# Two attention layers with FP4 feed-forward and top-2 mixture of experts

A Trainium2 kernel in raw Bass, and a series of changes to it. Each change is traced through the code, then its result is given.

SP loads inputs and most weights (Pool loads the FP4 ones), passes the split q and k through a DRAM scratch to build bf16 stacks, and stores the output of each of 8 batches. PE runs all matmuls and transposes into three rotating `ring` banks, two `sums` banks and two `mx` banks. ACT does the exponentials, Silu and many PSUM copies, DVE does normalisation, FP4 rounding, maxima, routing and accumulation, and Pool makes `rstd`, the residual sums and the third bf16 part. Seven turns run in a `Fori` and the eighth is written out; each turn of the loop also prepares layer 0 of the next batch. Semaphores order the engines: `Ring.at` gives each use of the `ring` and `sums` banks its bank and that bank's number of earlier uses, which `ring_full`, `ring_free` and `acc_free` are compared with.

## The kernel

This version passes the check below.

~~~python
import concourse.bass as bass
from concourse import mybir
from concourse.alu_op_type import AluOpType as ALU
from contextlib import ExitStack
FP32 = mybir.dt.float32
BF16 = mybir.dt.bfloat16
I32 = mybir.dt.int32
U32 = mybir.dt.uint32
ACT = mybir.ActivationFunctionType
AX = mybir.AxisListType
P = 128
B, T = 8, 512
NT = T // P
NH, HD = 16, 8
NP = 3
SK = NP * NP * HD
SKM = SK + 2
VW = HD + 1
HG = 4
NG = NH // HG
F0 = 352
FC = [(0, 128), (128, 128), (256, 96)]
QB = 16
NE, FE = 9, 512
EC = FE // P
EPS = 1e-5
SCALE = 1.0 / float(HD) ** 0.5
NRING, NACC, NMX, NE_SLOTS = 3, 2, 2, 4
class Ring:
    def __init__(self, banks, ahead, turn, last):
        self.banks = banks
        self.uses = {"ahead": ahead, "turn": turn, "last": last}
        self.index = {part: {name: n for n, name in enumerate(names)} for part, names in self.uses.items()}
    def count(self, part, bank, until=None):
        n = len(self.uses[part]) if until is None else until
        return len(range(bank, n, self.banks))
    def at(self, part, it, name):
        n = self.index[part][name]
        bank = n % self.banks
        before = self.count(part, bank, n)
        if part != "ahead":
            before = it * self.count("turn", bank) + (self.count("ahead", bank) + before)
        return bank, before
def ring_uses():
    def norm0():
        return ["xT0"]
    def qkv0():
        return ["q0", "k0", "v0"]
    def attend(l):
        return [("S", l, n) for n in range(NH * NT)] + [("oT", l, t) for t in range(NT)] + [("aT", l), ("out", l)]
    def turn(last):
        r = attend(0) + ["xT1", "q1", "k1", "v1", "r1", "lg"]
        for e in range(NE):
            if e == NE - 1:
                r += ["m1"]
            r += [("H", e, c) for c in range(EC)]
            if e == 1:
                r += ["wT"]
            if not last:
                r += {0: norm0(), 1: qkv0() + ["xqT"], 2: ffn_up(0) + ffn_up(1), 3: ffn_up(2) + ffn_up(3),
                      5: ["hT0", "hT1", "hT2"], 6: ["down"]}.get(e, [])
        r += attend(1)
        if not last:
            r += ["m0"]
        return r
    def ffn_up(t):
        return [("gate", t), ("up", t)]
    ahead = ["wg", "wu", "wd"] + norm0() + qkv0() + ["xqT"]
    for t in range(NT):
        ahead += ffn_up(t)
    ahead += ["hT0", "hT1", "hT2", "down", "m0"]
    acc = [("pv", 0, g) for g in range(NG)] + ["mb"] + [("o", e) for e in range(NE)] + [("pv", 1, g) for g in range(NG)]
    return Ring(NRING, ahead, turn(False), turn(True)), Ring(NACC, [], acc, acc)
def two_layers(nc, x, w_qkv, w_out0, b_out0, w_gate, w_up, w_down, wqT, wkT, wvT, woT, bq, bk, bv, bo,
               wr1, br1, wr2, br2, w1, b1, w2, b2, scratch, out):
    ring, accs = ring_uses()
    ctx = ExitStack()
    with ctx:
        def sb(name, shape, dt=FP32):
            return ctx.enter_context(nc.sbuf_tensor(name, shape, dt))
        def sem(name):
            return ctx.enter_context(nc.semaphore(name))
        ident = sb("ident", [P, P])
        wqkv_sb = sb("wqkv_sb", [P, 3 * P])
        wo_sb = [sb("wo0_sb", [P, P]), sb("wo1_sb", [P, P])]
        bo_sb = [sb("bo0_sb", [P, P]), sb("bo1_sb", [P, P])]
        wq1_sb, wk1_sb, wv1_sb = sb("wq1_sb", [P, P]), sb("wk1_sb", [P, P]), sb("wv1_sb", [P, P])
        bqk_sb = sb("bqk_sb", [P, 2])
        bv_sb = sb("bv_sb", [P, NT, P])
        wr1_sb, br1_sb = sb("wr1_sb", [P, 32]), sb("br1_sb", [32, 1])
        wr2_sb, br2_sb = sb("wr2_sb", [32, 8]), sb("br2_sb", [P, 8])
        w1_sb = sb("w1_sb", [P, NE, FE])
        b1_sb = sb("b1_sb", [P, NE * EC])
        w2_sb = sb("w2_sb", [P, NE, EC, P])
        b2_sb = sb("b2_sb", [NE, P])
        wgT, wuT = sb("wgT", [P, F0]), sb("wuT", [P, F0])
        wdT = sb("wdT", [P, 3, P])
        iota8 = sb("iota8", [P, 8])
        minus_half = sb("minus_half", [P, NT])
        x_sb = sb("x_sb", [P, NT, P])
        xn = sb("xn", [P, NT, P])
        xnT = [sb("xnT0", [P, T]), sb("xnT1", [P, T])]
        stats = sb("stats", [P, NT, 6])
        mv = sb("mv", [P, NT, 2])
        veps, rstd = sb("veps", [P, NT]), sb("rstd", [P, NT])
        qk_f = sb("qk_f", [P, 2, T])
        parts = sb("parts", [P, NP, 2, T], BF16)
        vs = [sb("vs0", [P, NT, NH, VW]), sb("vs1", [P, NT, NH, VW])]
        qs = [sb("qs0", [P, NH, T], BF16), sb("qs1", [P, NH, T], BF16)]
        ks = [sb("ks0", [P, NH, T], BF16), sb("ks1", [P, NH, T], BF16)]
        nm = [sb("nm0", [P, NT, NH]), sb("nm1", [P, NT, NH])]
        nm_hl = sb("nm_hl", [NH, 2, T], BF16)
        ex = sb("ex", [P, NE_SLOTS, HG, T])
        work = sb("work", [P, 4 * T])
        pv_sb = work[:, :].rearrange("p (g t) -> p g t", g=NG)
        h_sb = work[:, 0:NT * F0].rearrange("p (t f) -> p t f", t=NT)
        rden = sb("rden", [P, NT, NH])
        acc0, x1, macc = sb("acc0", [P, NT, P]), sb("x1", [P, NT, P]), sb("macc", [P, NT, P])
        sg = sb("sg", [P, 2, F0])
        hqT = sb("hqT", [P, 3, T])
        attT = hqT[:, 0, :]
        xq = sb("xq", [P, NT, P])
        att = xq
        xqT = sb("xqT", [P, T])
        binade = sb("binade", [P, 6 * P + F0])
        NQ = (6 * P + F0) // QB
        amax, qsc, qrs = sb("amax", [P, NQ]), sb("qsc", [P, NQ]), sb("qrs", [P, NQ])
        r1_sb = sb("r1_sb", [32, T])
        lg, lsort, le = sb("lg", [P, NT, 8]), sb("lsort", [P, NT, 8]), sb("le", [P, NT, 8])
        lidx, lidxf = sb("lidx", [P, NT, 8], U32), sb("lidxf", [P, NT, 8])
        gsum, gpair, e2, tg = sb("gsum", [P, NT]), sb("gpair", [P, NT, 2]), sb("e2", [P, NT]), sb("tg", [P, NT, 2])
        wa, wb = sb("wa", [P, NT, 8]), sb("wb", [P, NT, 8])
        w9 = sb("w9", [P, NT, NE])
        w9T = r1_sb[0:NE, :]
        rb = [ctx.enter_context(nc.psum_tensor(f"ring{i}", [P, 512], FP32)) for i in range(NRING)]
        ab = [ctx.enter_context(nc.psum_tensor(f"sums{i}", [P, 512], FP32)) for i in range(NACC)]
        mb = [ctx.enter_context(nc.psum_tensor(f"mx{i}", [P, 512], FP32)) for i in range(NMX)]
        ring_full = [sem(f"ring_full{i}") for i in range(NRING)]
        ring_free = [sem(f"ring_free{i}") for i in range(NRING)]
        acc_free = [sem(f"acc_free{i}") for i in range(NACC)]
        weights_in, fp4_in = sem("weights_in"), sem("fp4_in")
        consts_set, vec_set = sem("consts_set"), sem("vec_set")
        fp4_done = sem("fp4_done")
        x_in, x_used = sem("x_in"), sem("x_used")
        var_ready, rstd_ready = sem("var_ready"), sem("rstd_ready")
        xn_ready = sem("xn_ready")
        res_ready = sem("res_ready")
        qk_split, p3_ready = sem("qk_split"), sem("p3_ready")
        scratch_out = sem("scratch_out")
        stack_in = [sem("stack_in0"), sem("stack_in1")]
        mx_full, mx_free = sem("mx_full"), sem("mx_free")
        nm_row_in = [sem("nm_row_in0"), sem("nm_row_in1")]
        pv_done = sem("pv_done")
        xq_ready, h_ready = sem("xq_ready"), sem("h_ready")
        lgd_ready, le_ready, gd_ready, e2_ready = sem("lgd_ready"), sem("le_ready"), sem("gd_ready"), sem("e2_ready")
        w9_ready = sem("w9_ready")
        mb_done, o_done = sem("mb_done"), sem("o_done")
        macc_free = sem("macc_free")
        N_WEIGHT_DMAS, N_FP4_DMAS, N_STACK = 21, 7, 2 * NP * NP
        def wait(eng, s, value):
            if type(value) is not int or value > 0:
                eng.wait_ge(s, value)
        def nth(l, b):
            return b * 2 + (l + 1)
        def read_out(eng, part, it, name):
            bank, before = ring.at(part, it, name)
            eng.wait_ge(ring_free[bank], before + 1)
        block = ctx.enter_context(nc.Block())
        x_rows, out_rows = x.rearrange("b t c -> (b t) c"), out.rearrange("b t c -> (b t) c")
        @block.sync
        def _(sp):
            for dst, src in [(x_sb[:, :, :], None), (wqkv_sb[:, :], w_qkv), (wo_sb[0][:, :], w_out0), (wo_sb[1][:, :], woT),
                             (bo_sb[0][:, :], b_out0.partition_broadcast(P)),
                             (wq1_sb[:, :], wqT), (wk1_sb[:, :], wkT), (wv1_sb[:, :], wvT),
                             (bqk_sb[:, 0:1], bq.rearrange("(p a) -> p a", a=1)),
                             (bqk_sb[:, 1:2], bk.rearrange("(p a) -> p a", a=1)),
                             (bv_sb[:, 0, :], bv.partition_broadcast(P)), (bv_sb[:, 1, :], bv.partition_broadcast(P)),
                             (bv_sb[:, 2, :], bv.partition_broadcast(P)), (bv_sb[:, 3, :], bv.partition_broadcast(P)),
                             (wr1_sb[:, :], wr1), (br1_sb[:, :], br1.rearrange("(p a) -> p a", a=1)),
                             (wr2_sb[:, :], wr2), (br2_sb[:, :], br2.partition_broadcast(P)),
                             (w1_sb[:, :, :], w1), (b1_sb[:, :], b1),
                             (w2_sb[:, :, :, :], w2), (b2_sb[:, :], b2)]:
                if src is None:
                    sp.dma_start(dst, x[0].rearrange("(t p) c -> p t c", p=P)).then_inc(x_in, 16)
                else:
                    sp.dma_start(dst, src).then_inc(weights_in, 16)
            sp.dma_start(bo_sb[1][:, :], bo.partition_broadcast(P)).then_inc(macc_free, 16)
            registers = []
            def fixed(value):
                if type(value) is int:
                    return value
                register = sp.alloc_register(f"fixed{len(registers)}")
                registers.append(register)
                sp.reg_mov(register, value)
                return sp.snap(register)
            def x_values(b):
                return fixed(b), fixed(nth(0, b - 1)), fixed(b * T)
            def load_x(values):
                used, normed, row = values
                sp.wait_ge(x_used, used)
                sp.wait_ge(xn_ready, normed)
                sp.dma_start(x_sb[:, :, :], x_rows[bass.ds(row, T), :].rearrange("(t p) c -> p t c", p=P)).then_inc(x_in, 16)
            def stack_values(l, b):
                return fixed(nth(l, b)), fixed(nth(l, b) * 16)
            def load_stacks(l, values):
                split, stored = values
                sp.wait_ge(qk_split, split)
                sp.wait_ge(p3_ready, split)
                sp.dma_start(scratch[l].rearrange("i m p t -> p i m t"), parts[:, :, :, :]).then_inc(scratch_out, 16)
                sp.wait_ge(scratch_out, stored)
                for i in range(NP):
                    for j in range(NP):
                        r = (NP * i + j) * HD
                        sp.dma_start(qs[l][r:r + HD, :, :], scratch[l, i, 0].rearrange("(h d) t -> d h t", d=HD)).then_inc(stack_in[l], 16)
                        sp.dma_start(ks[l][r:r + HD, :, :], scratch[l, j, 1].rearrange("(h d) t -> d h t", d=HD)).then_inc(stack_in[l], 16)
            def read_out_values(part, it, name):
                bank, before = ring.at(part, it, name)
                return ring_free[bank], fixed(before + 1)
            def load_max_rows(l, values):
                sp.wait_ge(*values)
                for a in range(2):
                    sp.dma_start(qs[l][SK + a:SK + a + 1, :, :], nm_hl[:, a, :]).then_inc(nm_row_in[l], 16)
            def turn(it, part):
                last = part == "last"
                if not last:
                    next_x, stacks0 = x_values(it + 1), stack_values(0, it + 1)
                    rows0 = read_out_values(part, it, "m0")
                stacks1, rows1 = stack_values(1, it), read_out_values(part, it, "m1")
                out_written, out_row = read_out_values(part, it, ("out", 1)), fixed(it * T)
                if not last:
                    load_x(next_x)
                load_stacks(1, stacks1)
                if not last:
                    load_stacks(0, stacks0)
                load_max_rows(1, rows1)
                if not last:
                    load_max_rows(0, rows0)
                sp.wait_ge(*out_written)
                sp.dma_start(out_rows[bass.ds(out_row, T), :].rearrange("(t p) c -> p t c", p=P), macc[:, :, :]).then_inc(macc_free, 16)
            load_stacks(0, stack_values(0, 0))
            load_max_rows(0, read_out_values("ahead", 0, "m0"))
            with sp.Fori(0, B - 1) as it:
                turn(it, "turn")
            turn(B - 1, "last")
            sp.wait_ge(macc_free, 16 * B + 16)
        @block.gpsimd
        def _(pool):
            pool.memset(work[:, :], 0.0).then_inc(consts_set, 1)
            pool.wait_ge(consts_set, 1)
            for a, w in ((0, w_gate), (3, w_up)):
                for c, (f, n) in enumerate(FC):
                    pool.dma_start(work[0:n, (a + c) * P:(a + c + 1) * P], w[f:f + n, :]).then_inc(fp4_in, 16)
            pool.dma_start(work[:, 6 * P:6 * P + F0], w_down).then_inc(fp4_in, 16)
            pool.memset(ident[:, :], 0.0).then_inc(consts_set, 1)
            pool.wait_ge(consts_set, 2)
            pool.affine_select(out=ident[:, :], in_=ident[:, :], compare_op=ALU.not_equal, fill=1.0,
                               base=0, pattern=[[-1, P]], channel_multiplier=1).then_inc(consts_set, 1)
            pool.iota(iota8[:, :], pattern=[[1, 8]], base=0, channel_multiplier=0,
                      allow_small_or_imprecise_dtypes=True).then_inc(consts_set, 1)
            pool.memset(minus_half[:, :], -0.5).then_inc(consts_set, 1)
            pool.wait_ge(consts_set, 5)
            def norm(l, b):
                pool.wait_ge(var_ready, nth(l, b))
                pool.tensor_tensor(rstd[:, :], veps[:, :], minus_half[:, :], ALU.pow).then_inc(rstd_ready, 1)
                if l == 0:
                    for t in range(NT):
                        last = pool.tensor_tensor(acc0[:, t, :], x_sb[:, t, :], bo_sb[0][:, :], ALU.add)
                    last.then_inc(x_used, 1)
                else:
                    pool.wait_ge(macc_free, b * 16 + 16)
                    for t in range(NT):
                        last = pool.tensor_tensor(macc[:, t, :], x1[:, t, :], bo_sb[1][:, :], ALU.add)
                    last.then_inc(res_ready, 1)
            def third_part(l, b):
                pool.wait_ge(qk_split, nth(l, b))
                for m in range(2):
                    last = pool.tensor_tensor(parts[:, 2, m, :], qk_f[:, m, :], parts[:, 1, m, :], ALU.subtract)
                last.then_inc(p3_ready, 1)
            pool.wait_ge(weights_in, 16 * N_WEIGHT_DMAS)
            norm(0, 0)
            third_part(0, 0)
            with pool.Fori(0, B - 1) as it:
                norm(1, it)
                third_part(1, it)
                norm(0, it + 1)
                third_part(0, it + 1)
            norm(1, B - 1)
            third_part(1, B - 1)
        @block.scalar
        def _(act):
            def from_ring(part, it, name):
                bank, before = ring.at(part, it, name)
                act.wait_ge(ring_full[bank], before + 1)
                return rb[bank], ring_free[bank]
            def copy_out(part, it, name, dst, rows=P, width=T):
                bank, free = from_ring(part, it, name)
                act.copy(dst, bank[0:rows, 0:width]).then_inc(free, 1)
            def values0(part, it):
                bank, free = from_ring(part, it, "v0")
                act.copy(vs[0][:, :, :, 0:HD].rearrange("p t h d -> p (t h) d"),
                                bank[:, :].rearrange("p (n d) -> p n d", d=HD)).then_inc(free, 1)
            def gates(part, it, b, t):
                bank, free = from_ring(part, it, ("gate", t))
                if t >= 2:
                    read_out(act, part, it, ("up", t - 2))
                act.activation(sg[:, t % 2, :], bank[:, 0:F0], ACT.Silu).then_inc(free, 1)
            def attend(l, it, part):
                for n in range(NH * NT):
                    k = n // HG
                    if n % HG == 0:
                        if k >= NE_SLOTS:
                            act.wait_ge(pv_done, it * (2 * NG * NT) + (l * NG * NT + k - NE_SLOTS + 1))
                        elif k == 0 and l == 1:
                            act.wait_ge(o_done, it * NE + NE)
                    bank, free = from_ring(part, it, ("S", l, n))
                    act.activation(ex[:, k % NE_SLOTS, n % HG, :], bank[:, :], ACT.Exp, scale=SCALE).then_inc(free, 1)
                copy_out(part, it, ("aT", l), attT[:, :])
            def turn(it, part):
                last = part == "last"
                attend(0, it, part)
                copy_out(part, it, "xT1", xnT[1][:, :])
                bank, free = from_ring(part, it, "r1")
                act.activation(r1_sb[:, :], bank[0:32, :], ACT.Relu, bias=br1_sb[:, 0:1]).then_inc(free, 1)
                act.wait_ge(lgd_ready, it + 1)
                act.activation(le[:, :, :], le[:, :, :], ACT.Exp).then_inc(le_ready, 1)
                act.wait_ge(gd_ready, it + 1)
                act.activation(e2[:, :], e2[:, :], ACT.Exp, scale=0.5).then_inc(e2_ready, 1)
                for e in range(NE):
                    if e == 0:
                        act.wait_ge(pv_done, it * (2 * NG * NT) + NG * NT)
                    if e >= 2:
                        act.wait_ge(o_done, it * NE + (e - 1))
                    for c in range(EC):
                        bank, free = from_ring(part, it, ("H", e, c))
                        act.activation(ex[:, e % 2, c, :], bank[:, :], ACT.Silu, bias=b1_sb[:, e * EC + c:e * EC + c + 1]).then_inc(free, 1)
                    if e == 1:
                        copy_out(part, it, "wT", w9T[:, :], rows=NE)
                    if not last:
                        if e == 0:
                            copy_out(part, it, "xT0", xnT[0][:, :])
                        if e == 1:
                            values0(part, it)
                            copy_out(part, it, "xqT", xqT[:, :])
                        if e in (2, 3):
                            gates(part, it, it + 1, 2 * e - 4)
                            gates(part, it, it + 1, 2 * e - 3)
                        if e == 5:
                            ffn_hidden(part, it)
                attend(1, it, part)
            def ffn_hidden(part, it):
                for c, (f, n) in enumerate(FC):
                    copy_out(part, it, f"hT{c}", hqT[0:n, c, :], rows=n)
            for name, dst in (("wg", wgT), ("wu", wuT)):
                copy_out("ahead", 0, name, dst[:, :], width=F0)
            bank, free = from_ring("ahead", 0, "wd")
            act.copy(wdT[:, 0:2, :], bank[:, 0:2 * P].rearrange("p (c n) -> p c n", c=2))
            act.copy(wdT[0:FC[2][1], 2, :], bank[0:FC[2][1], 2 * P:3 * P]).then_inc(free, 1)
            copy_out("ahead", 0, "xT0", xnT[0][:, :])
            values0("ahead", 0)
            copy_out("ahead", 0, "xqT", xqT[:, :])
            for t in range(NT):
                gates("ahead", 0, 0, t)
            ffn_hidden("ahead", 0)
            act.wait_ge(weights_in, 16 * N_WEIGHT_DMAS)
            with act.Fori(0, B - 1) as it:
                turn(it, "turn")
            turn(B - 1, "last")
        @block.vector
        def _(dve):
            def from_ring(part, it, name):
                bank, before = ring.at(part, it, name)
                dve.wait_ge(ring_full[bank], before + 1)
                return rb[bank], ring_free[bank]
            def norm(l, b):
                src = x_sb if l == 0 else x1
                if l == 0:
                    dve.wait_ge(x_in, b * 16 + 16)
                for t in range(NT):
                    dve.bn_stats(stats[:, t, :], src[:, t, :])
                dve.drain()
                for t in range(NT):
                    dve.bn_aggr(mv[:, t, :], stats[:, t, :])
                dve.drain()
                dve.tensor_scalar(veps[:, :], mv[:, :, 1], EPS, None, ALU.add).then_inc(var_ready, 1)
                dve.wait_ge(rstd_ready, nth(l, b))
                for t in range(NT):
                    last = dve.tensor_scalar(xn[:, t, :], src[:, t, :], mv[:, t, 0:1], rstd[:, t:t + 1], ALU.subtract, ALU.mult)
                last.then_inc(xn_ready, 1)
            def split_qk(l, part, it, b):
                wait(dve, scratch_out, (nth(l, b) - 1) * 16)
                wait(dve, p3_ready, nth(l, b) - 1)
                for m, name in ((0, f"q{l}"), (1, f"k{l}")):
                    bank, free = from_ring(part, it, name)
                    if l == 0:
                        dve.tensor_copy(qk_f[:, m, :], bank[:, :]).then_inc(free, 1)
                    else:
                        dve.tensor_scalar(qk_f[:, m, :], bank[:, :], bqk_sb[:, m:m + 1], None, ALU.add).then_inc(free, 1)
                dve.drain()
                dve.tensor_copy(parts[:, 0, :, :], qk_f[:, :, :])
                dve.drain()
                dve.tensor_tensor(qk_f[:, :, :], qk_f[:, :, :], parts[:, 0, :, :], ALU.subtract)
                dve.drain()
                dve.tensor_copy(parts[:, 1, :, :], qk_f[:, :, :]).then_inc(qk_split, 1)
            def values1(part, it):
                bank, free = from_ring(part, it, "v1")
                dve.tensor_tensor(vs[1][:, :, :, 0:HD].rearrange("p t h d -> p (t h) d"),
                                         bank[:, :].rearrange("p (n d) -> p n d", d=HD),
                                         bv_sb[:, :, :].rearrange("p t (h d) -> p (t h) d", d=HD), ALU.add).then_inc(free, 1)
            def quantize(dst, src, n):
                nb = n // QB
                s3, d3 = src.rearrange("p (k q) -> p k q", q=QB), dst.rearrange("p (k q) -> p k q", q=QB)
                e2d = binade[:, 0:n]
                def each(a):
                    return a[:, 0:nb].unsqueeze(2).broadcast_to([P, nb, QB])
                dve.tensor_reduce(amax[:, 0:nb], s3, AX.X, ALU.max, apply_absolute_value=True)
                dve.drain()
                dve.tensor_scalar(qsc[:, 0:nb], amax[:, 0:nb], 1.0 / 6.0, 1e-12, ALU.mult, ALU.max)
                dve.drain()
                dve.reciprocal(qrs[:, 0:nb], qsc[:, 0:nb])
                dve.drain()
                dve.tensor_scalar(qrs[:, 0:nb], qrs[:, 0:nb], 1.0 - 2.0 ** -23, None, ALU.mult)
                dve.drain()
                dve.tensor_tensor(d3, s3, each(qrs), ALU.mult)
                dve.drain()
                dve.tensor_scalar(e2d.bitcast(I32), dst.bitcast(I32), 0x7F800000, None, ALU.bitwise_and)
                dve.drain()
                dve.tensor_scalar(e2d, e2d, 1.0, 1.5 * 2.0 ** 22, ALU.max, ALU.mult)
                dve.drain()
                dve.tensor_tensor(dst, dst, e2d, ALU.add)
                dve.drain()
                dve.tensor_tensor(dst, dst, e2d, ALU.subtract)
                dve.drain()
                return dve.tensor_tensor(d3, d3, each(qsc), ALU.mult)
            def quantize_x(b):
                dve.drain()
                quantize(xq[:, :, :].rearrange("p t c -> p (t c)"), xn[:, :, :].rearrange("p t c -> p (t c)"), T).then_inc(xq_ready, 1)
            def ffn_up(part, it, b, t):
                read_out(dve, part, it, ("gate", t))
                bank, free = from_ring(part, it, ("up", t))
                dve.tensor_tensor(h_sb[:, t, :], sg[:, t % 2, :], bank[:, 0:F0], ALU.mult).then_inc(free, 1)
                dve.drain()
                quantize(h_sb[:, t, :], h_sb[:, t, :], F0).then_inc(h_ready, 1)
            def ffn_down(part, it, b):
                bank, free = from_ring(part, it, "down")
                dve.wait_ge(x_used, b + 1)
                a = acc0[:, :, :].rearrange("p t c -> p (t c)")
                dve.tensor_tensor(a, a, bank[:, :], ALU.add).then_inc(free, 1)
            def maxima(l, b, h):
                for t in range(NT):
                    n = (nth(l, b) - 1) * (NH * NT) + (h * NT + t)
                    dve.wait_ge(mx_full, n + 1)
                    dve.tensor_reduce(nm[l][:, t, h:h + 1], mb[(h * NT + t) % NMX][:, :], AX.X, ALU.max, negate=True).then_inc(mx_free, 1)
            def max_rows(l, part, it, b):
                if l == 1:
                    dve.wait_ge(nm_row_in[0], b * 32 + 32)
                else:
                    wait(dve, nm_row_in[1], b * 32)
                bank, free = from_ring(part, it, f"m{l}")
                dve.tensor_copy(nm_hl[:, 0, :], bank[0:NH, :])
                dve.drain()
                dve.tensor_tensor(nm_hl[:, 1, :], bank[0:NH, :], nm_hl[:, 0, :], ALU.subtract).then_inc(free, 1)
            def sums_out(l, part, it, g):
                bank, before = accs.at(part, it, ("pv", l, g))
                dve.wait_ge(pv_done, it * (2 * NG * NT) + (l * NG * NT + (g + 1) * NT))
                dve.tensor_copy(pv_sb[:, g, :], ab[bank][:, :]).then_inc(acc_free[bank], 1)
            def attend(l, part, it):
                for k in range(NG * NT):
                    if l == 1 and part == "turn":
                        maxima(0, it + 1, k)
                    if k % NT == 0 and k > 0:
                        sums_out(l, part, it, k // NT - 1)
                sums_out(l, part, it, NG - 1)
                for t in range(NT):
                    bank, free = from_ring(part, it, ("oT", l, t))
                    heads = bank[:, :].rearrange("p (h c) -> p h c", c=32)
                    dve.reciprocal(rden[:, t, :], heads[:, :, HD])
                    dve.drain()
                    dve.tensor_tensor(att[:, t, :].rearrange("p (h d) -> p h d", d=HD), heads[:, :, 0:HD],
                                             rden[:, t, :].unsqueeze(2).broadcast_to([P, NH, HD]), ALU.mult).then_inc(free, 1)
                bank, free = from_ring(part, it, ("out", l))
                if l == 0:
                    dve.tensor_tensor(x1[:, :, :].rearrange("p t c -> p (t c)"), acc0[:, :, :].rearrange("p t c -> p (t c)"), bank[:, :], ALU.add).then_inc(free, 1)
                    dve.drain()
                else:
                    dve.tensor_tensor(macc[:, :, :].rearrange("p t c -> p (t c)"), macc[:, :, :].rearrange("p t c -> p (t c)"), bank[:, :], ALU.add).then_inc(free, 1)
            def router(part, it):
                bank, free = from_ring(part, it, "lg")
                dve.tensor_tensor(lg[:, :, :], bank[:, 0:NT * 8].rearrange("p (t e) -> p t e", e=8),
                                  br2_sb[:, :].unsqueeze(1).broadcast_to([P, NT, 8]), ALU.add).then_inc(free, 1)
                dve.drain()
                for t in range(NT):
                    dve.max(lsort[:, t, :], lg[:, t, :])
                dve.drain()
                dve.tensor_tensor(le[:, :, :], lsort[:, :, :], lsort[:, :, 0:1].broadcast_to([P, NT, 8]), ALU.subtract).then_inc(lgd_ready, 1)
                for t in range(NT):
                    dve.max_index(lidx[:, t, :], lsort[:, t, :], lg[:, t, :])
                dve.drain()
                dve.tensor_copy(lidxf[:, :, :], lidx[:, :, :])
                dve.wait_ge(le_ready, it + 1)
                dve.tensor_reduce(gsum[:, :], le[:, :, :], AX.X, ALU.add)
                dve.drain()
                dve.reciprocal(gsum[:, :], gsum[:, :])
                dve.drain()
                dve.tensor_tensor(gpair[:, :, :], le[:, :, 0:2], gsum[:, :].unsqueeze(2).broadcast_to([P, NT, 2]), ALU.mult)
                dve.drain()
                dve.tensor_tensor(e2[:, :], gpair[:, :, 1], gpair[:, :, 0], ALU.subtract).then_inc(gd_ready, 1)
                dve.wait_ge(e2_ready, it + 1)
                dve.tensor_scalar(tg[:, :, 1], e2[:, :], 1.0, None, ALU.add)
                dve.drain()
                dve.reciprocal(tg[:, :, 0], tg[:, :, 1])
                dve.drain()
                dve.tensor_tensor(tg[:, :, 1], tg[:, :, 0], e2[:, :], ALU.mult)
                dve.drain()
                for t in range(NT):
                    dve.tensor_scalar(wa[:, t, :], iota8[:, :], lidxf[:, t, 0:1], tg[:, t, 0:1], ALU.is_equal, ALU.mult)
                    dve.tensor_scalar(wb[:, t, :], iota8[:, :], lidxf[:, t, 1:2], tg[:, t, 1:2], ALU.is_equal, ALU.mult)
                dve.drain()
                dve.tensor_tensor(w9[:, :, 1:NE], wa[:, :, :], wb[:, :, :], ALU.add).then_inc(w9_ready, 1)
            def add_expert(part, it, e):
                bank, before = accs.at(part, it, ("o", e))
                dve.drain()
                dve.wait_ge(o_done, it * NE + (e + 1))
                for t in range(NT):
                    last = dve.scalar_tensor_tensor(macc[:, t, :], ab[bank][:, t * P:(t + 1) * P], w9[:, t, e:e + 1],
                                                    macc[:, t, :], ALU.mult, ALU.add)
                last.then_inc(acc_free[bank], 1)
            def turn(part, it):
                last = part == "last"
                attend(0, part, it)
                norm(1, it)
                split_qk(1, part, it, it)
                values1(part, it)
                router(part, it)
                if not last:
                    norm(0, it + 1)
                    quantize_x(it + 1)
                for e in range(NE):
                    if e == NE - 1:
                        max_rows(1, part, it, it)
                    if 4 <= e < 8:
                        for c in range(EC):
                            maxima(1, it, (e - 4) * EC + c)
                    if e == 1:
                        bank, before = accs.at(part, it, "mb")
                        dve.wait_ge(mb_done, it + 1)
                        dve.wait_ge(res_ready, it + 1)
                        m = macc[:, :, :].rearrange("p t c -> p (t c)")
                        dve.tensor_tensor(m, m, ab[bank][:, :], ALU.add).then_inc(acc_free[bank], 1)
                    if not last:
                        if e == 1:
                            split_qk(0, part, it, it + 1)
                        if e in (2, 3):
                            ffn_up(part, it, it + 1, 2 * e - 4)
                            ffn_up(part, it, it + 1, 2 * e - 3)
                        if e == 6:
                            ffn_down(part, it, it + 1)
                    if e >= 1:
                        add_expert(part, it, e - 1)
                add_expert(part, it, NE - 1)
                attend(1, part, it)
                if not last:
                    max_rows(0, part, it, it + 1)
            for l in range(2):
                dve.memset(ks[l][64:P, :, :], 1.0)
                dve.memset(vs[l][:, :, :, HD:VW], 1.0)
            for i in range(NACC):
                dve.memset(ab[i][:, :], 0.0).then_inc(acc_free[i], 1)
            dve.memset(w9[:, :, 0:1], 1.0).then_inc(vec_set, 1)
            dve.wait_ge(fp4_in, 16 * N_FP4_DMAS)
            dve.wait_ge(consts_set, 5)
            quantize(work[:, 0:6 * P + F0], work[:, 0:6 * P + F0], 6 * P + F0).then_inc(fp4_done, 1)
            dve.wait_ge(weights_in, 16 * N_WEIGHT_DMAS)
            norm(0, 0)
            split_qk(0, "ahead", 0, 0)
            quantize_x(0)
            read_out(dve, "ahead", 0, "wd")
            for t in range(NT):
                ffn_up("ahead", 0, 0, t)
            ffn_down("ahead", 0, 0)
            for h in range(NH):
                maxima(0, 0, h)
            max_rows(0, "ahead", 0, 0)
            with dve.Fori(0, B - 1) as it:
                turn("turn", it)
            turn("last", B - 1)
        @block.tensor
        def _(pe):
            def to_ring(part, it, name):
                bank, before = ring.at(part, it, name)
                wait(pe, ring_free[bank], before)
                return rb[bank], ring_full[bank]
            def transpose_tiles(part, it, name, src, cols=P):
                bank, full = to_ring(part, it, name)
                for t in range(NT):
                    last = pe.transpose(bank[0:cols, t * P:(t + 1) * P], src(t), ident[:, :])
                last.then_inc(full, 1)
            def product(part, it, name, lhsT, rhs, rows=P, width=T):
                bank, full = to_ring(part, it, name)
                pe.matmul(bank[0:rows, 0:width], lhsT, rhs, start=True, stop=True).then_inc(full, 1)
            def token_product(part, it, name, src, w, width=P):
                bank, full = to_ring(part, it, name)
                for t in range(NT):
                    last = pe.matmul(bank[:, t * width:(t + 1) * width], src[:, t * P:(t + 1) * P], w, start=True, stop=True)
                last.then_inc(full, 1)
            def norm0(part, it, b):
                pe.wait_ge(xn_ready, nth(0, b))
                transpose_tiles(part, it, "xT0", lambda t: xn[:, t, :])
            def qkv0(part, it, b):
                read_out(pe, part, it, "xT0")
                product(part, it, "q0", wqkv_sb[:, 0:P], xnT[0][:, :])
                product(part, it, "k0", wqkv_sb[:, P:2 * P], xnT[0][:, :])
                token_product(part, it, "v0", xnT[0], wqkv_sb[:, 2 * P:3 * P])
            def quantized_x(part, it, b):
                pe.wait_ge(xq_ready, b + 1)
                transpose_tiles(part, it, "xqT", lambda t: xq[:, t, :])
            def ffn_up(part, it, b, t):
                if t == 0:
                    read_out(pe, part, it, "xqT")
                product(part, it, ("gate", t), xqT[:, t * P:(t + 1) * P], wgT[:, :], width=F0)
                product(part, it, ("up", t), xqT[:, t * P:(t + 1) * P], wuT[:, :], width=F0)
            def ffn_hidden(part, it, b):
                pe.wait_ge(h_ready, b * NT + NT)
                for c, (f, n) in enumerate(FC):
                    transpose_tiles(part, it, f"hT{c}", lambda t: h_sb[:, t, f:f + n], cols=n)
            def ffn_down(part, it, b):
                read_out(pe, part, it, "hT2")
                bank, full = to_ring(part, it, "down")
                for t in range(NT):
                    for c, (f, n) in enumerate(FC):
                        last = pe.matmul(bank[:, t * P:(t + 1) * P], hqT[0:n, c, t * P:(t + 1) * P], wdT[0:n, c, :],
                                         start=c == 0, stop=c == len(FC) - 1)
                last.then_inc(full, 1)
            def maxima(l, b, h):
                if h == 0:
                    pe.wait_ge(stack_in[l], (b + 1) * (16 * N_STACK))
                for t in range(NT):
                    n = (nth(l, b) - 1) * (NH * NT) + (h * NT + t)
                    if type(n) is not int or n >= NMX:
                        pe.wait_ge(mx_free, n - (NMX - 1))
                    pe.matmul(mb[(h * NT + t) % NMX][:, :], qs[l][0:SK, h, t * P:(t + 1) * P], ks[l][0:SK, h, :],
                              start=True, stop=True).then_inc(mx_full, 1)
            def max_rows(l, part, it, b):
                bank, full = to_ring(part, it, f"m{l}")
                pe.wait_ge(mx_free, nth(l, b) * (NH * NT))
                for t in range(NT):
                    last = pe.transpose(bank[0:NH, t * P:(t + 1) * P], nm[l][:, t, :], ident[:, :])
                last.then_inc(full, 1)
            def weighted_sums(l, part, it, k):
                g, s = k // NT, k % NT
                bank, before = accs.at(part, it, ("pv", l, g))
                if s == 0:
                    pe.wait_ge(acc_free[bank], before + 1)
                read_out(pe, part, it, ("S", l, (k + 1) * HG - 1))
                for j in range(HG):
                    last = pe.matmul(ab[bank][32 * j:32 * j + VW, :], vs[l][:, s, HG * g + j, :], ex[:, k % NE_SLOTS, j, :],
                                     start=s == 0, stop=s == NT - 1, tile_position=(0, 32 * j))
                last.then_inc(pv_done, 1)
            def attend(l, part, it):
                pe.wait_ge(stack_in[l], (it + 1) * (16 * N_STACK))
                pe.wait_ge(nm_row_in[l], it * 32 + 32)
                if l == 1:
                    read_out(pe, part, it, "v1")
                for k in range(NG * NT):
                    g, s = k // NT, k % NT
                    for j in range(HG):
                        h = HG * g + j
                        bank, full = to_ring(part, it, ("S", l, k * HG + j))
                        pe.matmul(bank[:, :], ks[l][0:SKM, h, s * P:(s + 1) * P], qs[l][0:SKM, h, :], start=True, stop=True).then_inc(full, 1)
                        if l == 1 and part == "turn" and j == 0:
                            maxima(0, it + 1, k)
                    if k >= 1:
                        weighted_sums(l, part, it, k - 1)
                weighted_sums(l, part, it, NG * NT - 1)
                bank, before = accs.at(part, it, ("pv", l, NG - 1))
                pe.wait_ge(acc_free[bank], before + 2)
                for t in range(NT):
                    bank, full = to_ring(part, it, ("oT", l, t))
                    for g in range(NG):
                        last = pe.transpose(bank[:, g * P:(g + 1) * P], pv_sb[:, g, t * P:(t + 1) * P], ident[:, :])
                    last.then_inc(full, 1)
                read_out(pe, part, it, ("oT", l, NT - 1))
                transpose_tiles(part, it, ("aT", l), lambda t: att[:, t, :])
                read_out(pe, part, it, ("aT", l))
                token_product(part, it, ("out", l), attT, wo_sb[l][:, :])
            def expert_out(part, it, e):
                bank, before = accs.at(part, it, ("o", e))
                pe.wait_ge(acc_free[bank], before + 1)
                read_out(pe, part, it, ("H", e, EC - 1))
                for t in range(NT):
                    for c in range(EC):
                        last = pe.matmul(ab[bank][:, t * P:(t + 1) * P], ex[:, e % 2, c, t * P:(t + 1) * P], w2_sb[:, e, c, :],
                                         start=c == 0, stop=c == EC - 1)
                last.then_inc(o_done, 1)
            def turn(part, it):
                last_turn = part == "last"
                attend(0, part, it)
                pe.wait_ge(xn_ready, nth(1, it))
                transpose_tiles(part, it, "xT1", lambda t: xn[:, t, :])
                read_out(pe, part, it, "xT1")
                product(part, it, "q1", wq1_sb[:, :], xnT[1][:, :])
                product(part, it, "k1", wk1_sb[:, :], xnT[1][:, :])
                token_product(part, it, "v1", xnT[1], wv1_sb[:, :])
                product(part, it, "r1", wr1_sb[:, :], xnT[1][:, :], rows=32)
                read_out(pe, part, it, "r1")
                token_product(part, it, "lg", r1_sb, wr2_sb[:, :], width=8)
                for e in range(NE):
                    if e == NE - 1:
                        max_rows(1, part, it, it)
                    for c in range(EC):
                        product(part, it, ("H", e, c), w1_sb[:, e, c * P:(c + 1) * P], xnT[1][:, :])
                        if 4 <= e < 8:
                            maxima(1, it, (e - 4) * EC + c)
                    if e == 1:
                        pe.wait_ge(w9_ready, it + 1)
                        transpose_tiles(part, it, "wT", lambda t: w9[:, t, :], cols=NE)
                        bank, before = accs.at(part, it, "mb")
                        pe.wait_ge(acc_free[bank], before + 1)
                        read_out(pe, part, it, "wT")
                        for t in range(NT):
                            last = pe.matmul(ab[bank][:, t * P:(t + 1) * P], w9T[:, t * P:(t + 1) * P], b2_sb[:, :], start=True, stop=True)
                        last.then_inc(mb_done, 1)
                    if not last_turn:
                        if e == 0:
                            norm0(part, it, it + 1)
                        if e == 1:
                            qkv0(part, it, it + 1)
                            quantized_x(part, it, it + 1)
                        if e in (2, 3):
                            ffn_up(part, it, it + 1, 2 * e - 4)
                            ffn_up(part, it, it + 1, 2 * e - 3)
                        if e == 5:
                            ffn_hidden(part, it, it + 1)
                        if e == 6:
                            ffn_down(part, it, it + 1)
                    if e >= 1:
                        expert_out(part, it, e - 1)
                expert_out(part, it, NE - 1)
                attend(1, part, it)
                if not last_turn:
                    max_rows(0, part, it, it + 1)
            pe.wait_ge(consts_set, 5)
            pe.wait_ge(vec_set, 1)
            pe.wait_ge(fp4_done, 1)
            for name, a in (("wg", 0), ("wu", 3)):
                bank, full = to_ring("ahead", 0, name)
                for c, (f, n) in enumerate(FC):
                    last = pe.transpose(bank[:, f:f + n], work[0:n, (a + c) * P:(a + c + 1) * P], ident[0:n, 0:n])
                last.then_inc(full, 1)
            bank, full = to_ring("ahead", 0, "wd")
            for c, (f, n) in enumerate(FC):
                last = pe.transpose(bank[0:n, c * P:(c + 1) * P], work[:, 6 * P + f:6 * P + f + n], ident[:, :])
            last.then_inc(full, 1)
            pe.wait_ge(weights_in, 16 * N_WEIGHT_DMAS)
            norm0("ahead", 0, 0)
            qkv0("ahead", 0, 0)
            quantized_x("ahead", 0, 0)
            read_out(pe, "ahead", 0, "wd")
            for t in range(NT):
                ffn_up("ahead", 0, 0, t)
            ffn_hidden("ahead", 0, 0)
            ffn_down("ahead", 0, 0)
            for h in range(NH):
                maxima(0, 0, h)
            max_rows(0, "ahead", 0, 0)
            with pe.Fori(0, B - 1) as it:
                turn("turn", it)
            turn("last", B - 1)
def kernel(**inputs):
    import numpy as np
    import concourse.bacc as bacc
    from concourse.bass_utils import run_bass_kernel_spmd
    def a(name):
        return np.asarray(inputs[name])
    arrays = {
        "x": a("L0_attn_x"),
        "w_qkv": a("L0_attn_w_qkv"), "w_out0": a("L0_attn_w_out"), "b_out0": a("L0_attn_b_out"),
        "w_gate": a("L0_ffn_w_gate"), "w_up": a("L0_ffn_w_up"), "w_down": a("L0_ffn_w_down"),
        "wqT": a("L1_attn_Wq").T, "wkT": a("L1_attn_Wk").T, "wvT": a("L1_attn_Wv").T, "woT": a("L1_attn_Wo").T,
        "bq": a("L1_attn_bq"), "bk": a("L1_attn_bk"), "bv": a("L1_attn_bv"), "bo": a("L1_attn_bo"),
        "wr1": a("L1_ffn_Wr1"), "br1": a("L1_ffn_br1"), "wr2": a("L1_ffn_Wr2"), "br2": a("L1_ffn_br2"),
        "w1": np.concatenate([a("L1_ffn_Ws1")[None], a("L1_ffn_We1")]).transpose(1, 0, 2),
        "b1": np.concatenate([a("L1_ffn_bs1")[None], a("L1_ffn_be1")]).reshape(NE * EC, P).T,
        "w2": np.concatenate([a("L1_ffn_Ws2")[None], a("L1_ffn_We2")]).reshape(NE, EC, P, P).transpose(2, 0, 1, 3),
        "b2": np.concatenate([a("L1_ffn_bs2")[None], a("L1_ffn_be2")]),
    }
    arrays = {name: np.ascontiguousarray(v) for name, v in arrays.items()}
    nc = bacc.Bacc("TRN2", target_bir_lowering=False, num_devices=1)
    args = {name: nc.dram_tensor(name, v.shape, FP32, kind="ExternalInput").ap() for name, v in arrays.items()}
    scratch = nc.dram_tensor("scratch", (2, NP, 2, P, T), BF16, kind="Internal").ap()
    out = nc.dram_tensor("out", (B, T, P), FP32, kind="ExternalOutput").ap()
    two_layers(nc, **args, scratch=scratch, out=out)
    r = run_bass_kernel_spmd(nc, [arrays], core_ids=[0])
    return r.results[0]["out"]
~~~

## The check

Each version is built for the chip and then run in the instruction-level simulator with its race detector on. The run must end, and the outputs must be finite and agree with the reference within bounds. A version can fail by a data race (a PSUM bank conflict among them), a semaphore race, a deadlock, NaN or inf, wrong values, a read of memory that it has not written, or a refusal by the build. The simulator fills memory that was never written with NaN and refuses most reads of bytes that still belong to an earlier tile.

## Change 1, to the kernel above

~~~diff
--- before.py
+++ after.py
@@ -155,8 +155,8 @@
         lgd_ready, le_ready, gd_ready, e2_ready = sem("lgd_ready"), sem("le_ready"), sem("gd_ready"), sem("e2_ready")
         w9_ready = sem("w9_ready")
         mb_done, o_done = sem("mb_done"), sem("o_done")
-        macc_free = sem("macc_free")
-        N_WEIGHT_DMAS, N_FP4_DMAS, N_STACK = 21, 7, 2 * NP * NP
+        out_stored = sem("out_stored")
+        N_WEIGHT_DMAS, N_FP4_DMAS, N_STACK = 22, 7, 2 * NP * NP
         def wait(eng, s, value):
             if type(value) is not int or value > 0:
                 eng.wait_ge(s, value)
@@ -170,7 +170,7 @@
         @block.sync
         def _(sp):
             for dst, src in [(x_sb[:, :, :], None), (wqkv_sb[:, :], w_qkv), (wo_sb[0][:, :], w_out0), (wo_sb[1][:, :], woT),
-                             (bo_sb[0][:, :], b_out0.partition_broadcast(P)),
+                             (bo_sb[0][:, :], b_out0.partition_broadcast(P)), (bo_sb[1][:, :], bo.partition_broadcast(P)),
                              (wq1_sb[:, :], wqT), (wk1_sb[:, :], wkT), (wv1_sb[:, :], wvT),
                              (bqk_sb[:, 0:1], bq.rearrange("(p a) -> p a", a=1)),
                              (bqk_sb[:, 1:2], bk.rearrange("(p a) -> p a", a=1)),
@@ -184,7 +184,6 @@
                     sp.dma_start(dst, x[0].rearrange("(t p) c -> p t c", p=P)).then_inc(x_in, 16)
                 else:
                     sp.dma_start(dst, src).then_inc(weights_in, 16)
-            sp.dma_start(bo_sb[1][:, :], bo.partition_broadcast(P)).then_inc(macc_free, 16)
             registers = []
             def fixed(value):
                 if type(value) is int:
@@ -201,13 +200,16 @@
                 sp.wait_ge(xn_ready, normed)
                 sp.dma_start(x_sb[:, :, :], x_rows[bass.ds(row, T), :].rearrange("(t p) c -> p t c", p=P)).then_inc(x_in, 16)
             def stack_values(l, b):
-                return fixed(nth(l, b)), fixed(nth(l, b) * 16)
+                return (fixed(nth(l, b)), fixed(b * (16 * N_STACK)), fixed(nth(l, b) * 16),
+                        fixed(b * (2 * NG * NT) - (1 - l) * (NG * NT)))
             def load_stacks(l, values):
-                split, stored = values
+                split, stacked_before, stored, sums_before = values
                 sp.wait_ge(qk_split, split)
                 sp.wait_ge(p3_ready, split)
+                wait(sp, stack_in[l], stacked_before)
                 sp.dma_start(scratch[l].rearrange("i m p t -> p i m t"), parts[:, :, :, :]).then_inc(scratch_out, 16)
                 sp.wait_ge(scratch_out, stored)
+                wait(sp, pv_done, sums_before)
                 for i in range(NP):
                     for j in range(NP):
                         r = (NP * i + j) * HD
@@ -236,13 +238,13 @@
                 if not last:
                     load_max_rows(0, rows0)
                 sp.wait_ge(*out_written)
-                sp.dma_start(out_rows[bass.ds(out_row, T), :].rearrange("(t p) c -> p t c", p=P), macc[:, :, :]).then_inc(macc_free, 16)
+                sp.dma_start(out_rows[bass.ds(out_row, T), :].rearrange("(t p) c -> p t c", p=P), macc[:, :, :]).then_inc(out_stored, 16)
             load_stacks(0, stack_values(0, 0))
             load_max_rows(0, read_out_values("ahead", 0, "m0"))
             with sp.Fori(0, B - 1) as it:
                 turn(it, "turn")
             turn(B - 1, "last")
-            sp.wait_ge(macc_free, 16 * B + 16)
+            sp.wait_ge(out_stored, 16 * B)
         @block.gpsimd
         def _(pool):
             pool.memset(work[:, :], 0.0).then_inc(consts_set, 1)
@@ -267,7 +269,7 @@
                         last = pool.tensor_tensor(acc0[:, t, :], x_sb[:, t, :], bo_sb[0][:, :], ALU.add)
                     last.then_inc(x_used, 1)
                 else:
-                    pool.wait_ge(macc_free, b * 16 + 16)
+                    wait(pool, out_stored, b * 16)
                     for t in range(NT):
                         last = pool.tensor_tensor(macc[:, t, :], x1[:, t, :], bo_sb[1][:, :], ALU.add)
                     last.then_inc(res_ready, 1)
@@ -564,7 +566,7 @@
                 dve.memset(ks[l][64:P, :, :], 1.0)
                 dve.memset(vs[l][:, :, :, HD:VW], 1.0)
             for i in range(NACC):
-                dve.memset(ab[i][:, :], 0.0).then_inc(acc_free[i], 1)
+                dve.memset(ab[i][:, :], 0.0)
             dve.memset(w9[:, :, 0:1], 1.0).then_inc(vec_set, 1)
             dve.wait_ge(fp4_in, 16 * N_FP4_DMAS)
             dve.wait_ge(consts_set, 5)
@@ -649,7 +651,7 @@
                 g, s = k // NT, k % NT
                 bank, before = accs.at(part, it, ("pv", l, g))
                 if s == 0:
-                    pe.wait_ge(acc_free[bank], before + 1)
+                    wait(pe, acc_free[bank], before)
                 read_out(pe, part, it, ("S", l, (k + 1) * HG - 1))
                 for j in range(HG):
                     last = pe.matmul(ab[bank][32 * j:32 * j + VW, :], vs[l][:, s, HG * g + j, :], ex[:, k % NE_SLOTS, j, :],
@@ -672,7 +674,7 @@
                         weighted_sums(l, part, it, k - 1)
                 weighted_sums(l, part, it, NG * NT - 1)
                 bank, before = accs.at(part, it, ("pv", l, NG - 1))
-                pe.wait_ge(acc_free[bank], before + 2)
+                pe.wait_ge(acc_free[bank], before + 1)
                 for t in range(NT):
                     bank, full = to_ring(part, it, ("oT", l, t))
                     for g in range(NG):
@@ -684,7 +686,7 @@
                 token_product(part, it, ("out", l), attT, wo_sb[l][:, :])
             def expert_out(part, it, e):
                 bank, before = accs.at(part, it, ("o", e))
-                pe.wait_ge(acc_free[bank], before + 1)
+                wait(pe, acc_free[bank], before)
                 read_out(pe, part, it, ("H", e, EC - 1))
                 for t in range(NT):
                     for c in range(EC):
@@ -714,7 +716,7 @@
                         pe.wait_ge(w9_ready, it + 1)
                         transpose_tiles(part, it, "wT", lambda t: w9[:, t, :], cols=NE)
                         bank, before = accs.at(part, it, "mb")
-                        pe.wait_ge(acc_free[bank], before + 1)
+                        wait(pe, acc_free[bank], before)
                         read_out(pe, part, it, "wT")
                         for t in range(NT):
                             last = pe.matmul(ab[bank][:, t * P:(t + 1) * P], w9T[:, t * P:(t + 1) * P], b2_sb[:, :], start=True, stop=True)
~~~

The change moves the `bo` load under `weights_in`, renames `macc_free` to `out_stored`, drops the `acc_free` increments of the opening memsets with PE's thresholds lowered by one, and adds `stack_in` and `pv_done` waits to `load_stacks`. Two things are to be checked: whether the memsets of `ab` finish before PE first writes those banks, and whether each added `load_stacks` wait is reached without work queued behind it.

After the memsets of `ab`, DVE's queue holds the `w9` memset and `quantize(work[...])`, which drains between its steps and ends in `fp4_done`. PE awaits `fp4_done` before its first transpose. The Trainium skill's PSUM page states that a drain waits for the engine to go fully idle, so both memsets are finished by then. `acc_free` now starts at 0 and each of a bank's 9 reads per turn adds 1, so `before` means every earlier use has been read, and `before + 1` covers group 3's copy, which DVE has queued behind the other three.

`stack_in[l]` is awaited at b * 288; the b earlier calls issued 18 DMAs of 16 each, all ahead on SP. `pv_done` gains 16 per layer. Layer 1 awaits it * 32, the earlier turns' sums. Layer 0 awaits it * 32 + 16, adding this turn's `attend(0)`, whose stacks and maximum rows SP loaded one turn earlier, or before the loop for turn 0. Neither needs a later SP transfer, and -16 before the loop is skipped.

The list holds 22 weight loads, so Pool's wait for 352 covers `bo_sb[1]`; eight stores bring `out_stored` to 128.

Verdict: it passes the check.

Result: the version passed the check.

## Change 2, to the kernel above

~~~diff
--- before.py
+++ after.py
@@ -649,7 +649,7 @@
                 g, s = k // NT, k % NT
                 bank, before = accs.at(part, it, ("pv", l, g))
                 if s == 0:
-                    pe.wait_ge(acc_free[bank], before + 1)
+                    wait(pe, acc_free[bank], before)
                 read_out(pe, part, it, ("S", l, (k + 1) * HG - 1))
                 for j in range(HG):
                     last = pe.matmul(ab[bank][32 * j:32 * j + VW, :], vs[l][:, s, HG * g + j, :], ex[:, k % NE_SLOTS, j, :],
@@ -672,7 +672,7 @@
                         weighted_sums(l, part, it, k - 1)
                 weighted_sums(l, part, it, NG * NT - 1)
                 bank, before = accs.at(part, it, ("pv", l, NG - 1))
-                pe.wait_ge(acc_free[bank], before + 2)
+                pe.wait_ge(acc_free[bank], before + 1)
                 for t in range(NT):
                     bank, full = to_ring(part, it, ("oT", l, t))
                     for g in range(NG):
~~~

The change lowers by one the `acc_free` threshold that `weighted_sums` awaits at `s == 0` and the one that `attend` awaits before the `oT` transposes. Two things are to be checked: whether `weighted_sums` starts a group only after DVE has read the previous contents of `ab[bank]`, and whether the transposes read `pv_sb` only after the last `sums_out` has written it.

Layer 0's four groups take banks 0, 1, 0, 1, and the opening memset raises each `acc_free[i]` to 1. In turn 0, group 2 is bank 0's second use, so `before` is 1 and PE awaits `acc_free[0]` ≥ 1. The memset alone supplies that. The copy of group 0 in `sums_out`, `dve.tensor_copy(pv_sb[:, g, :], ab[bank][:, :])`, raises the count to 2, which PE does not await.

The other wait in `weighted_sums` ahead of that matmul is `read_out` of score 35 (k = 8), freed by ACT, as are the ring banks of the scores issued before it. ACT's `Exp` there awaits `pv_done` ≥ 5, which PE itself counts. Nothing on this path passes through DVE. PE may write `ab[0]` while DVE still reads it, and the Trainium skill's PSUM page says such accesses to one bank and quadrant are not arbitrated and collide.

Before the `oT` transposes, group 3 has `before` = 1 in bank 1 and PE awaits 2: the memset and group 1's copy. The copies of groups 2 and 3 into `pv_sb` are then unawaited, a second fault. PE gets there only after k = 15, so group 2's write is met first.

Verdict: it fails with a data race.

Result: the version failed with a data race.

~~~text
PsumBankConflict: PSUM bank conflict (core 0): PE WRITE(sums0) and the earlier DVE READ(sums0) both use PSUM bank 3, partitions 0-31, and nothing orders them: the earlier instruction is DVE instruction #157 and engine PE is only synchronized with DVE instructions through #156. Two engines may not access one 2048-byte PSUM bank within the same 32-partition quadrant at the same time, reads included and whether or not their bytes overlap (here partitions 0-127 on DVE and 0-8 on PE): the bank is one single-ported RAM per partition and the hardware does not arbitrate. On trn2 the NEFF runs to completion and NRT reports TRAINIUM_NC_ERROR_TYPE_PSUM_COLLISION (NRT_EXEC_COMPLETED_WITH_ERR, code 1004), a colliding read can return corrupted data and a colliding Activation or DVE write is mostly dropped; measured for every pairing of a PE write, an Activation read or write and a DVE read or write in one block, clean across quadrants and across banks. Order the two with a semaphore wait, or put them on different banks. (neuron-cc's scheduler fences such pairs, in a pass concourse does not run; Tile serializes the accesses to each PSUM bank.)
[cut]
~~~

## Change 3, to the kernel above

~~~diff
--- before.py
+++ after.py
@@ -310,7 +310,9 @@
                     if n % HG == 0:
                         if k >= NE_SLOTS:
                             act.wait_ge(pv_done, it * (2 * NG * NT) + (l * NG * NT + k - NE_SLOTS + 1))
-                        elif k == 0 and l == 1:
+                        elif k == 0 and l == 0:
+                            wait(act, pv_done, it * (2 * NG * NT))
+                        elif k == 0:
                             act.wait_ge(o_done, it * NE + NE)
                     bank, free = from_ring(part, it, ("S", l, n))
                     act.activation(ex[:, k % NE_SLOTS, n % HG, :], bank[:, :], ACT.Exp, scale=SCALE).then_inc(free, 1)
~~~

The change makes ACT wait, before the first `Exp` of layer 0 in each turn, for `pv_done` to reach `it * (2 * NG * NT)`, and keeps the `o_done` wait for layer 1. Two things are to be checked: whether PE can reach that `pv_done` count without this turn's `Exp` results, and whether every first write to an `ex` slot still follows the last read of its old contents.

PE increments `pv_done` once per `weighted_sums`: 16 per layer, 32 per turn. The awaited `it * (2 * NG * NT)` counts only the turns before this one, and is 0 in turn 0. ACT's preceding work is `copy_out(part, it, ("aT", l), attT[:, :])` for layer 1 of the previous turn. PE issued those transposes behind that layer's sixteenth sum, and the Trainium skill's TensorE page states that matmuls complete in program order. The count stands before ACT asks for it, and no `Exp` of this turn enters it.

For layer 0, k = 0 to 3 overwrite slots 0 to 3, last holding the previous layer 1's k = 12 to 15; it * 32 includes their reads. From k = 4 the wait of k - 3 sums into the layer covers the slot's old block.

For layer 1, slots 0 and 1 last held experts 8 and 7, and the branch `elif k == 0:` still awaits `o_done` ≥ it * 9 + 9. Slots 2 and 3 held layer 0's k = 14 and 15, whose reads ACT awaited at `e == 0` through it * 32 + 16. That wait also covers the writes of experts 0 and 1, and from `e == 2` the `o_done` wait covers expert e - 2. Every overwrite follows its reads.

Verdict: it passes the check.

Result: the version passed the check.

## Change 4, to the kernel above

~~~diff
--- before.py
+++ after.py
@@ -684,7 +684,7 @@
                 token_product(part, it, ("out", l), attT, wo_sb[l][:, :])
             def expert_out(part, it, e):
                 bank, before = accs.at(part, it, ("o", e))
-                pe.wait_ge(acc_free[bank], before + 1)
+                wait(pe, acc_free[bank], before)
                 read_out(pe, part, it, ("H", e, EC - 1))
                 for t in range(NT):
                     for c in range(EC):
@@ -714,7 +714,7 @@
                         pe.wait_ge(w9_ready, it + 1)
                         transpose_tiles(part, it, "wT", lambda t: w9[:, t, :], cols=NE)
                         bank, before = accs.at(part, it, "mb")
-                        pe.wait_ge(acc_free[bank], before + 1)
+                        wait(pe, acc_free[bank], before)
                         read_out(pe, part, it, "wT")
                         for t in range(NT):
                             last = pe.matmul(ab[bank][:, t * P:(t + 1) * P], w9T[:, t * P:(t + 1) * P], b2_sb[:, :], start=True, stop=True)
~~~

The change lowers by one the `acc_free` thresholds that PE awaits in `expert_out` and before the `mb` product. Two things are to be checked: whether the `mb` matmuls start only after `sums_out` has copied the earlier sums out of that bank, and whether `expert_out` writes `ab[bank]` only after DVE has added the bank's previous contents into `macc`.

The `mb` product uses bank 0, last filled by layer 0's group 2. Ahead of it stands `pe.wait_ge(w9_ready, it + 1)`. DVE raises `w9_ready` at the end of `router`, after all of `attend(0)`'s `sums_out` copies and many drains. Group 2's copy is therefore finished, whatever the `acc_free` threshold.

In `expert_out`, expert 1 takes bank 0 after `mb`, with `before` = it * 9 + 3. In the last turn that is 66. `acc_free[0]` holds 1 from the memset, 63 from seven turns and 2 from the copies of groups 0 and 2: already 66. DVE's add of `ab[bank]` into `macc` under `mb_done` would make it 67 and is not awaited. PE's remaining waits here are for expert hidden blocks and `wT`, freed by ACT. PE may write `ab[0]` while DVE reads the `mb` sums, a collision on one bank.

Earlier turns hide this: `xqT` reuses the ring bank of `q0`, which DVE frees behind the `mb` add. The last turn has neither. Expert 2 has the same gap in bank 1, against `add_expert` of expert 0, but PE reaches it later.

Verdict: it fails with a data race.

Result: the version failed with a data race.

~~~text
PsumBankConflict: PSUM bank conflict (core 0): PE WRITE(sums0) and the earlier DVE READ(sums0) both use PSUM bank 3, partitions 0-31, and nothing orders them: the earlier instruction is DVE instruction #2414 and engine PE is only synchronized with DVE instructions through #2413. Two engines may not access one 2048-byte PSUM bank within the same 32-partition quadrant at the same time, reads included and whether or not their bytes overlap (here partitions 0-127 on DVE and 0-127 on PE): the bank is one single-ported RAM per partition and the hardware does not arbitrate. On trn2 the NEFF runs to completion and NRT reports TRAINIUM_NC_ERROR_TYPE_PSUM_COLLISION (NRT_EXEC_COMPLETED_WITH_ERR, code 1004), a colliding read can return corrupted data and a colliding Activation or DVE write is mostly dropped; measured for every pairing of a PE write, an Activation read or write and a DVE read or write in one block, clean across quadrants and across banks. Order the two with a semaphore wait, or put them on different banks. (neuron-cc's scheduler fences such pairs, in a pass concourse does not run; Tile serializes the accesses to each PSUM bank.)
[cut]
~~~

## Change 5, on top of change 1

~~~diff
--- before.py
+++ after.py
@@ -166,7 +166,6 @@
             bank, before = ring.at(part, it, name)
             eng.wait_ge(ring_free[bank], before + 1)
         block = ctx.enter_context(nc.Block())
-        x_rows, out_rows = x.rearrange("b t c -> (b t) c"), out.rearrange("b t c -> (b t) c")
         @block.sync
         def _(sp):
             for dst, src in [(x_sb[:, :, :], None), (wqkv_sb[:, :], w_qkv), (wo_sb[0][:, :], w_out0), (wo_sb[1][:, :], woT),
@@ -184,63 +183,41 @@
                     sp.dma_start(dst, x[0].rearrange("(t p) c -> p t c", p=P)).then_inc(x_in, 16)
                 else:
                     sp.dma_start(dst, src).then_inc(weights_in, 16)
-            registers = []
-            def fixed(value):
-                if type(value) is int:
-                    return value
-                register = sp.alloc_register(f"fixed{len(registers)}")
-                registers.append(register)
-                sp.reg_mov(register, value)
-                return sp.snap(register)
-            def x_values(b):
-                return fixed(b), fixed(nth(0, b - 1)), fixed(b * T)
-            def load_x(values):
-                used, normed, row = values
-                sp.wait_ge(x_used, used)
-                sp.wait_ge(xn_ready, normed)
-                sp.dma_start(x_sb[:, :, :], x_rows[bass.ds(row, T), :].rearrange("(t p) c -> p t c", p=P)).then_inc(x_in, 16)
-            def stack_values(l, b):
-                return (fixed(nth(l, b)), fixed(b * (16 * N_STACK)), fixed(nth(l, b) * 16),
-                        fixed(b * (2 * NG * NT) - (1 - l) * (NG * NT)))
-            def load_stacks(l, values):
-                split, stacked_before, stored, sums_before = values
-                sp.wait_ge(qk_split, split)
-                sp.wait_ge(p3_ready, split)
-                wait(sp, stack_in[l], stacked_before)
+            def load_x(b):
+                sp.wait_ge(x_used, b)
+                sp.wait_ge(xn_ready, nth(0, b - 1))
+                sp.dma_start(x_sb[:, :, :], x[b].rearrange("(t p) c -> p t c", p=P)).then_inc(x_in, 16)
+            def load_stacks(l, b):
+                sp.wait_ge(qk_split, nth(l, b))
+                sp.wait_ge(p3_ready, nth(l, b))
+                wait(sp, stack_in[l], b * (16 * N_STACK))
                 sp.dma_start(scratch[l].rearrange("i m p t -> p i m t"), parts[:, :, :, :]).then_inc(scratch_out, 16)
-                sp.wait_ge(scratch_out, stored)
-                wait(sp, pv_done, sums_before)
+                sp.wait_ge(scratch_out, nth(l, b) * 16)
+                if type(b) is not int or b > 0:
+                    sp.wait_ge(pv_done, b * (2 * NG * NT) - (1 - l) * (NG * NT))
                 for i in range(NP):
                     for j in range(NP):
                         r = (NP * i + j) * HD
                         sp.dma_start(qs[l][r:r + HD, :, :], scratch[l, i, 0].rearrange("(h d) t -> d h t", d=HD)).then_inc(stack_in[l], 16)
                         sp.dma_start(ks[l][r:r + HD, :, :], scratch[l, j, 1].rearrange("(h d) t -> d h t", d=HD)).then_inc(stack_in[l], 16)
-            def read_out_values(part, it, name):
-                bank, before = ring.at(part, it, name)
-                return ring_free[bank], fixed(before + 1)
-            def load_max_rows(l, values):
-                sp.wait_ge(*values)
+            def load_max_rows(l, part, it):
+                read_out(sp, part, it, f"m{l}")
                 for a in range(2):
                     sp.dma_start(qs[l][SK + a:SK + a + 1, :, :], nm_hl[:, a, :]).then_inc(nm_row_in[l], 16)
             def turn(it, part):
                 last = part == "last"
                 if not last:
-                    next_x, stacks0 = x_values(it + 1), stack_values(0, it + 1)
-                    rows0 = read_out_values(part, it, "m0")
-                stacks1, rows1 = stack_values(1, it), read_out_values(part, it, "m1")
-                out_written, out_row = read_out_values(part, it, ("out", 1)), fixed(it * T)
+                    load_x(it + 1)
+                load_stacks(1, it)
                 if not last:
-                    load_x(next_x)
-                load_stacks(1, stacks1)
+                    load_stacks(0, it + 1)
+                load_max_rows(1, part, it)
                 if not last:
-                    load_stacks(0, stacks0)
-                load_max_rows(1, rows1)
-                if not last:
-                    load_max_rows(0, rows0)
-                sp.wait_ge(*out_written)
-                sp.dma_start(out_rows[bass.ds(out_row, T), :].rearrange("(t p) c -> p t c", p=P), macc[:, :, :]).then_inc(out_stored, 16)
-            load_stacks(0, stack_values(0, 0))
-            load_max_rows(0, read_out_values("ahead", 0, "m0"))
+                    load_max_rows(0, part, it)
+                read_out(sp, part, it, ("out", 1))
+                sp.dma_start(out[it].rearrange("(t p) c -> p t c", p=P), macc[:, :, :]).then_inc(out_stored, 16)
+            load_stacks(0, 0)
+            load_max_rows(0, "ahead", 0)
             with sp.Fori(0, B - 1) as it:
                 turn(it, "turn")
             turn(B - 1, "last")
@@ -312,7 +289,9 @@
                     if n % HG == 0:
                         if k >= NE_SLOTS:
                             act.wait_ge(pv_done, it * (2 * NG * NT) + (l * NG * NT + k - NE_SLOTS + 1))
-                        elif k == 0 and l == 1:
+                        elif k == 0 and l == 0:
+                            wait(act, pv_done, it * (2 * NG * NT))
+                        elif k == 0:
                             act.wait_ge(o_done, it * NE + NE)
                     bank, free = from_ring(part, it, ("S", l, n))
                     act.activation(ex[:, k % NE_SLOTS, n % HG, :], bank[:, :], ACT.Exp, scale=SCALE).then_inc(free, 1)
@@ -520,8 +499,8 @@
                 dve.tensor_tensor(w9[:, :, 1:NE], wa[:, :, :], wb[:, :, :], ALU.add).then_inc(w9_ready, 1)
             def add_expert(part, it, e):
                 bank, before = accs.at(part, it, ("o", e))
-                dve.drain()
                 dve.wait_ge(o_done, it * NE + (e + 1))
+                dve.drain()
                 for t in range(NT):
                     last = dve.scalar_tensor_tensor(macc[:, t, :], ab[bank][:, t * P:(t + 1) * P], w9[:, t, e:e + 1],
                                                     macc[:, t, :], ALU.mult, ALU.add)
~~~

The change replaces SP's precomputed registers with inline expressions and direct indexing of `x` and `out`, adds an ACT wait on `pv_done` before layer 0's first `Exp`, and puts the `o_done` wait ahead of the drain in `add_expert`. Two things are to be checked: whether SP's inline expressions give the same thresholds and rows in every turn, and whether earlier `macc` writes are complete when `add_expert` reads them.

In the version it starts from, `fixed` stores expressions of `it` at the top of a turn, and `it` is constant through the turn. Inline, `load_x(it + 1)` awaits `x_used` ≥ it + 1 and `xn_ready` ≥ 2 * it + 1, and `x[b]` names the 512 rows from b * 512. `load_stacks` keeps `stack_in` at b * 288, `scratch_out` at `nth(l, b) * 16`, and `pv_done` at it * 32 for layer 1 and it * 32 + 16 for layer 0. Before the loop b is the integer 0 and the `pv_done` wait is skipped, as -16 was. `read_out` awaits the same `before + 1`, and `out[it]` names the same rows.

DVE's `macc` writes, the `mb` add and earlier `add_expert` calls, all stand ahead of `dve.drain()`, which still precedes the first `scalar_tensor_tensor`. Pool's write is covered by `res_ready` before the `mb` add. From DVE `expert_out` needs reads of older bank contents, queued ahead of DVE's `o_done` wait, and that wait has moved past nothing but a drain, so it closes no circle.

ACT's it * 32 counts earlier turns' sums, which PE issued before the `aT` transposes ACT has already copied.

Verdict: it passes the check.

Result: the version passed the check.

## Change 6, to the kernel above

~~~diff
--- before.py
+++ after.py
@@ -672,7 +672,7 @@
                         weighted_sums(l, part, it, k - 1)
                 weighted_sums(l, part, it, NG * NT - 1)
                 bank, before = accs.at(part, it, ("pv", l, NG - 1))
-                pe.wait_ge(acc_free[bank], before + 2)
+                pe.wait_ge(acc_free[bank], before + 1)
                 for t in range(NT):
                     bank, full = to_ring(part, it, ("oT", l, t))
                     for g in range(NG):
@@ -684,7 +684,7 @@
                 token_product(part, it, ("out", l), attT, wo_sb[l][:, :])
             def expert_out(part, it, e):
                 bank, before = accs.at(part, it, ("o", e))
-                pe.wait_ge(acc_free[bank], before + 1)
+                wait(pe, acc_free[bank], before)
                 read_out(pe, part, it, ("H", e, EC - 1))
                 for t in range(NT):
                     for c in range(EC):
@@ -714,7 +714,7 @@
                         pe.wait_ge(w9_ready, it + 1)
                         transpose_tiles(part, it, "wT", lambda t: w9[:, t, :], cols=NE)
                         bank, before = accs.at(part, it, "mb")
-                        pe.wait_ge(acc_free[bank], before + 1)
+                        wait(pe, acc_free[bank], before)
                         read_out(pe, part, it, "wT")
                         for t in range(NT):
                             last = pe.matmul(ab[bank][:, t * P:(t + 1) * P], w9T[:, t * P:(t + 1) * P], b2_sb[:, :], start=True, stop=True)
~~~

The change lowers by one the `acc_free` thresholds that PE awaits before the `oT` transposes, in `expert_out` and before the `mb` product, and leaves the one in `weighted_sums`. Two things are to be checked: whether the `oT` transposes read `pv_sb` only after the last `sums_out` has written it, and whether `expert_out` writes `ab[bank]` only after DVE has read its previous contents.

In turn 0 layer 0's groups use banks 0, 1, 0, 1, and each `acc_free[i]` starts at 1 from its memset. `weighted_sums` awaits 2 on bank 0 before group 2 and 2 on bank 1 before group 3, so the copies of groups 0 and 1 into `pv_sb` are ordered. Before the transposes, `accs.at` gives group 3 bank 1 and `before` = 1, so PE awaits 2 again: the memset and group 1's copy. The copies of groups 2 and 3 would raise both counts to 3, which PE does not await here.

The ring banks of the first three `oT` uses are freed by ACT's `Exp` of the scores, with no path through DVE. The transpose loop runs g = 0 to 3, so at g = 2 PE can read `pv_sb[:, 2, :]`, part of `work`, before `sums_out` has written it, and gets the buffer's earlier contents.

`expert_out` holds a second fault. In the last turn expert 1 awaits 7 * 9 + 3 = 66 on bank 0, reached by 1 + 63 + 2 before DVE adds the `mb` sums into `macc`. The transposes of turn 0 come first.

Verdict: it fails with a data race.

Result: the version failed with a data race.

~~~text
RaceCondition: Single-core race (core 0)
READ(work) without proper synchronization with prior op WRITE(work) which is DVE instruction #159, but this READ is only synchronized with DVE instructions through #158.
Prior Instruction I-1797 : DVE TensorCopy wait:S[pv_done]>=R[DVE_tmp_1794] out=[dt.float32@work_set+1024:[[2048, 128], [1, 512]]] in=[dt.float32@sums0_set:[[512, 128], [1, 512]]]  update:S[acc_free0]++1
Current Instruction I-3610 :  PE Matmult out=[dt.float32@ring1_set+256:[[512, 128], [1, 128]]] in=[dt.float32@ident_set:[[128, 128], [1, 128]], dt.float32@work_set+1024:[[2048, 128], [1, 128]]] start_tensor_calc=True stop_tensor_calc=True is_transpose=True tile_size=(128, 128) tile_position=(0, 0) 
~~~
